# A change to a kernel

A Trainium2 kernel in Tile for eight cores. Each change is traced through the code before it is run; then its result is given, and at the end why.

## The inputs

From the reference program:

~~~python
kernel_name = 'mk_prb_d1_jaxref_r2_07ff84'
_drawn_inputs = setup_float32
def setup_float32(seed: int=0):
    np.random.seed(seed)
    _w = jnp.asarray
    def _L0_attn_setup():
        import jax, jax.numpy as jnp
        import numpy as np
        N_HEAD = 16
        Q_DIM = 64
        V_DIM = 64
        WINDOW = 129
        DIL = 1
        key = jax.random.key(0)
        ks = jax.random.split(key, 9)
        B, N, E = (1, 1024, 512)
        s = 0.02
        return {'x': jax.random.normal(ks[0], (B, N, E), jnp.float32), 'Wq': jax.random.normal(ks[1], (E, N_HEAD * Q_DIM), jnp.float32) * s, 'bq': jax.random.normal(ks[2], (N_HEAD * Q_DIM,), jnp.float32) * s, 'Wk': jax.random.normal(ks[3], (E, N_HEAD * Q_DIM), jnp.float32) * s, 'bk': jax.random.normal(ks[4], (N_HEAD * Q_DIM,), jnp.float32) * s, 'Wv': jax.random.normal(ks[5], (E, N_HEAD * V_DIM), jnp.float32) * s, 'bv': jax.random.normal(ks[6], (N_HEAD * V_DIM,), jnp.float32) * s, 'Wo': jax.random.normal(ks[7], (N_HEAD * V_DIM, E), jnp.float32) * s, 'bo': jax.random.normal(ks[8], (E,), jnp.float32) * s}
    _L0_attn_in = _L0_attn_setup()
    def _L0_ffn_setup():
        import jax, jax.numpy as jnp
        import numpy as np
        D_MODEL = 512
        M = 64
        INNER = 16
        key = jax.random.key(0)
        ks = jax.random.split(key, 9)
        def init(k, shape, fan_in):
            bound = 1.0 / np.sqrt(fan_in)
            return jax.random.uniform(k, shape, jnp.float32, -bound, bound)
        x = jax.random.normal(ks[0], (16, 2048, D_MODEL), dtype=jnp.float32)
        Win = init(ks[1], (D_MODEL, M), D_MODEL)
        bin_ = init(ks[2], (M,), D_MODEL)
        W1 = init(ks[3], (M, INNER), 1)
        b1 = init(ks[4], (M, INNER), 1)
        W2 = init(ks[5], (M, INNER), INNER)
        b2 = init(ks[6], (M,), INNER)
        Wout = init(ks[7], (M, D_MODEL), M)
        bout = init(ks[8], (D_MODEL,), M)
        return {'x': x, 'Win': Win, 'bin_': bin_, 'W1': W1, 'b1': b1, 'W2': W2, 'b2': b2, 'Wout': Wout, 'bout': bout}
    _L0_ffn_in = _L0_ffn_setup()
    _d = {'L0_attn_x': _L0_attn_in['x'], 'L0_attn_Wq': _L0_attn_in['Wq'], 'L0_attn_bq': _L0_attn_in['bq'], 'L0_attn_Wk': _L0_attn_in['Wk'], 'L0_attn_bk': _L0_attn_in['bk'], 'L0_attn_Wv': _L0_attn_in['Wv'], 'L0_attn_bv': _L0_attn_in['bv'], 'L0_attn_Wo': _L0_attn_in['Wo'], 'L0_attn_bo': _L0_attn_in['bo'], 'L0_ffn_Win': _L0_ffn_in['Win'], 'L0_ffn_bin_': _L0_ffn_in['bin_'], 'L0_ffn_W1': _L0_ffn_in['W1'], 'L0_ffn_b1': _L0_ffn_in['b1'], 'L0_ffn_W2': _L0_ffn_in['W2'], 'L0_ffn_b2': _L0_ffn_in['b2'], 'L0_ffn_Wout': _L0_ffn_in['Wout'], 'L0_ffn_bout': _L0_ffn_in['bout']}
    _x0 = _d['L0_attn_x']
    _d['L0_attn_x'] = jax.random.normal(jax.random.fold_in(jax.random.key(0), 1), (8, 1024, 512), dtype=_x0.dtype)
    del _x0
    return _d
def setup_float32(seed=0):
    import zlib
    import numpy as np
    out = dict(_drawn_inputs(seed))
    spreads = {}
    factors = {'L0_attn_bq': 25.596,
     'L0_attn_bk': 41.617,
     'L0_attn_bv': 4.228,
     'L0_attn_bo': 3.025,
     'L0_ffn_bin_': 8.0}
    for name, (base, spread) in spreads.items():
        noise = np.random.default_rng([zlib.crc32(name.encode()), seed]).standard_normal(out[name].shape)
        drawn = base * np.exp(spread * noise) if base else spread * noise
        out[name] = jnp.asarray(drawn.astype(out[name].dtype))
    for name, factor in factors.items():
        out[name] = (out[name] * factor).astype(out[name].dtype)
    return out
def setup_inputs():
    return {k: jnp.asarray(v).astype(jnp.bfloat16) for k, v in setup_float32(0).items()}
~~~

## The kernel

This version passes the check below.

~~~python
from contextlib import ExitStack
import concourse.bass as bass
import concourse.tile as tile
from concourse import mybir
from concourse.libnrt import PhysicalAddress, get_dma_mask_from_physical, logical_to_physical_core_id
from concourse.masks import make_identity
BF = mybir.dt.bfloat16
F32 = mybir.dt.float32
AF = mybir.ActivationFunctionType
ALU = mybir.AluOpType
AX = mybir.AxisListType
ENG = mybir.EngineType
def input_shard_spec():
    return {"L0_attn_x": (("core_a", "core_b", "hbm"), None, None)}
def root_of(arm):
    rank = arm.logical % 8
    return rank, logical_to_physical_core_id(arm.logical - rank, arm.node_id_4)
def kernel(tc, ins, outs):
    nc = tc.nc
    out = outs[0]
    g = {k.replace("L0_attn_", "").replace("L0_ffn_", ""): v for k, v in ins.items()}
    N, E = 1024, 512
    groups = [list(range(8))]
    nc.scalar.preload_act_table_set("natural_log_exp_and_others")
    with (
        tc.sbuf_pool(name="const", bufs=1) as cp,
        tc.sbuf_pool(name="work", bufs=2) as wp,
        tc.psum_pool(name="ps", bufs=2) as pp,
        ExitStack() as exits,
        ExitStack() as stack,
    ):
        x_sb = cp.tile([128, 8, E], BF, name="x_sb")
        wv = cp.tile([128, 4, 1024], BF, name="wv")
        wq = cp.tile([128, 4, 1024], BF, name="wq")
        wk = cp.tile([128, 4, 1024], BF, name="wk")
        wo = cp.tile([128, 8, E], BF, name="wo")
        win = cp.tile([128, 4, 64], BF, name="win")
        woa = cp.tile([128, E], BF, name="woa")
        wob = cp.tile([128, E], BF, name="wob")
        brow = cp.tile([32, 128], BF, name="brow")
        bcol = cp.tile([128, 32], F32, name="bcol")
        w12 = cp.tile([128, 3, 16], BF, name="w12")
        fcol = cp.tile([128, 2], BF, name="fcol")
        ident = cp.tile([128, 128], BF, name="ident")
        ones = cp.tile([128, 64], BF, name="ones")
        halves = cp.tile([128, 2], BF, name="halves")
        eps = cp.tile([128, 1], F32, name="eps")
        c768 = cp.tile([128, 1], F32, name="c768")
        xnT = cp.tile([128, 4, 64 + N], BF, name="xnT")
        V = cp.tile([128, 9, 1024], BF, name="V")
        qT = cp.tile([128, 8, N], BF, name="qT")
        kT = cp.tile([128, 8, 64 + N + 64], BF, name="kT")
        make_identity(nc, ident[:])
        nc.vector.memset(eps[:], 1e-5)
        nc.vector.memset(c768[:], 768.0)
        nc.vector.memset(ones[:], 1.0)
        nc.vector.memset(halves[:], 0.0)
        nc.vector.memset(halves[0:64, 0:1], 1.0)
        nc.vector.memset(halves[64:128, 1:2], 1.0)
        xv = g["x"][0].rearrange("(t p) e -> p t e", p=128)
        wr = {n: g[n][:, :].rearrange("(k p) f -> p k f", p=128) for n in ("Wv", "Wk", "Wq", "Wo", "Win")}
        dma, gdma = nc.sync.dma_start, nc.gpsimd.dma_start
        dma(out=x_sb[:, 0:1, :], in_=xv[:, 0:1, :])
        dma(out=x_sb[:, 1:2, :], in_=xv[:, 1:2, :])
        dma(out=wv[:, :, 0:512], in_=wr["Wv"][:, :, 0:512])
        dma(out=x_sb[:, 2:4, :], in_=xv[:, 2:4, :])
        dma(out=x_sb[:, 4:8, :], in_=xv[:, 4:8, :])
        dma(out=win[:], in_=wr["Win"])
        dma(out=wv[:, :, 512:], in_=wr["Wv"][:, :, 512:])
        dma(out=wk[:], in_=wr["Wk"])
        dma(out=wq[:], in_=wr["Wq"])
        def both(ap):
            return ap.unsqueeze(0).broadcast_to((2,) + tuple(ap.shape))
        for j, n in enumerate(("W1", "b1", "W2")):
            nc.scalar.dma_start(out=w12[:, j, :], in_=both(g[n][:, :]))
        for j, n in enumerate(("bin_", "b2")):
            gdma(out=fcol[:, j : j + 1], in_=both(g[n][:].unsqueeze(1)))
        for j, n in enumerate(("bq", "bk", "bv")):
            gdma(out=brow[8 * j : 8 * j + 8, :], in_=g[n][:].rearrange("(a b) -> a b", b=128))
        for j, n in enumerate(("bo", "bout")):
            gdma(out=brow[24 + 4 * j : 28 + 4 * j, :], in_=g[n][:].rearrange("(a b) -> a b", b=128))
        dma(out=wo[:], in_=wr["Wo"])
        dma(out=woa[0:64, :], in_=g["Wout"][:, :])
        dma(out=wob[64:128, :], in_=g["Wout"][:, :])
        nc.gpsimd.memset(V[0:64, 0, :], 0.0)
        nc.gpsimd.memset(V[64:128, 8, :], 0.0)
        nc.gpsimd.memset(kT[:, :, 0:64], 0.0)
        nc.gpsimd.memset(kT[:, :, 64 + N :], 0.0)
        nc.gpsimd.memset(woa[64:128, :], 0.0)
        nc.gpsimd.memset(wob[0:64, :], 0.0)
        bvT = cp.tile([128, 8], BF, name="bvT")
        bocol = cp.tile([128, 4], F32, name="bocol")
        ccol = cp.tile([128, 4], BF, name="ccol")
        crow = cp.tile([4, 128], BF, name="crow")
        C = cp.tile([128, 8, 8], F32, name="C")
        s_sb = cp.tile([128, 512], BF, name="s_sb")
        gacc = cp.tile([128, 512], F32, name="gacc")
        gT = cp.tile([128, 512], BF, name="gT")
        w12f = cp.tile([128, 3, 16], F32, name="w12f")
        gcon = cp.tile([128, 3], F32, name="gcon")
        gcb = cp.tile([128, 16], F32, name="gcb")
        cb = cp.tile([128, E], BF, name="cb")
        esum = cp.tile([128, 32], F32, name="esum")
        recv = cp.tile([128, 8, 7, E], BF, name="recv")
        xns = {}
        def stats(t):
            st = wp.tile([128, 6], F32, name="st", bufs=4)
            mv = wp.tile([128, 2], F32, name="mv", bufs=4)
            rs = wp.tile([128, 1], F32, name="rs", bufs=4)
            nc.vector.bn_stats(st[:], x_sb[:, t, :])
            nc.vector.bn_aggr(mv[:], st[:])
            nc.scalar.activation(rs[:], mv[:, 1:2], AF.Ln, bias=eps[:])
            nc.scalar.activation(rs[:], rs[:], AF.Exp, scale=-0.5)
            xns[t] = mv, rs
        wide = ones[:].unsqueeze(1).broadcast_to((128, 8, 64))
        def norm_tile(t, warm_ups=0):
            mv, rs = xns.pop(t)
            xn = wp.tile([128, E], BF, name="xn")
            nc.vector.tensor_scalar(xn[:], x_sb[:, t, :], mv[:, 0:1], rs[:], ALU.subtract, ALU.mult)
            pt = hp.tile([128, 4, 128], BF, name="pt", bufs=4)
            for _ in range(warm_ups):
                nc.tensor.matmul(warm[0:64, :], ones[:], wide, start=True, stop=True)
            for k in range(4):
                nc.tensor.transpose(pt[:, k, :], xn[:, k * 128 : (k + 1) * 128], ident[:])
            for k in range(4):
                nc.tensor.matmul(
                    segp[:, k, 2 * t : 2 * t + 2], xn[:, k * 128 : (k + 1) * 128], halves[:], start=True, stop=True
                )
            nc.scalar.copy(xnT[:, :, 64 + t * 128 : 192 + t * 128], pt[:])
            if t == 7:
                nc.scalar.copy(xnT[:, :, 0:64], pt[:, :, 64:128])
        def bias_cols():
            pb = pp.tile([128, 32], BF, name="pb", tag="mm")
            nc.tensor.transpose(pb[:], brow[:], ident[0:32, 0:32])
            nc.vector.tensor_copy(bcol[:], pb[:])
            nc.vector.tensor_copy(bvT[:], pb[:, 16:24])
            nc.vector.tensor_tensor(bocol[:], bcol[:, 24:28], bcol[:, 28:32], ALU.add)
        def v_half(t, c, copy):
            p = pp.tile([128, 512], F32, name="pv", tag="mm")
            for k in range(4):
                nc.tensor.matmul(
                    p[:], xnT[:, k, t * 128 : t * 128 + 128], wv[:, k, c * 512 : c * 512 + 512],
                    start=k == 0, stop=k == 3,
                )
            sl = slice(c * 512, c * 512 + 512)
            if t == 0:
                copy(V[0:64, 8, sl], p[0:64, :])
                copy(V[64:128, 0, sl], p[64:128, :])
            else:
                copy(V[:, t, sl], p[:])
        def outside_sums():
            seg = cp.tile([128, 4, 18], F32, name="seg")
            nc.vector.memset(seg[:], 0.0)
            nc.vector.tensor_copy(seg[:, :, 1:17], segp[:])
            tot = cp.tile([128, 4], F32, name="tot")
            nc.vector.tensor_reduce(tot[:], seg[:], AX.X, ALU.add)
            pair = cp.tile([128, 4, 9], F32, name="pairs")
            sp2 = seg[:].rearrange("p k (a b) -> p k a b", b=2)
            nc.vector.tensor_tensor(pair[:], sp2[:, :, :, 0], sp2[:, :, :, 1], ALU.add)
            win8 = cp.tile([128, 4, 8], F32, name="win8")
            nc.vector.tensor_tensor(win8[:], pair[:, :, 0:8], pair[:, :, 1:9], ALU.add)
            xo = cp.tile([128, 4, 8], BF, name="xo")
            nc.vector.tensor_tensor(xo[:], tot[:].unsqueeze(2).broadcast_to((128, 4, 8)), win8[:], ALU.subtract)
            return xo
        def outside_v(xo):
            pc = pp.tile([128, 8, 8], F32, name="pc", tag="mm")
            for u in range(8):
                for k in range(4):
                    nc.tensor.matmul(
                        pc[:, u, :], wv[:, k, u * 128 : u * 128 + 128], xo[:, k, :], start=k == 0, stop=k == 3
                    )
            nc.vector.tensor_copy(C[:], pc[:])
        def qk_tile(w, b0, dst, off, u, lo, n, act=False):
            p = pp.tile([128, 512], F32, name="pqk", tag="mm")
            for k in range(4):
                nc.tensor.matmul(
                    p[:, :n], w[:, k, u * 128 : u * 128 + 128], xnT[:, k, 64 + lo : 64 + lo + n],
                    start=k == 0, stop=k == 3,
                )
            d, b = dst[:, u, off + lo : off + lo + n], bcol[:, b0 + u : b0 + u + 1]
            if act:
                nc.scalar.activation(d, p[:, :n], AF.Identity, bias=b)
            else:
                nc.vector.tensor_scalar(d, p[:, :n], b, None, ALU.add)
        def qk_group(w, b0, dst, off, u0, nu, lo):
            n = 512 // nu
            p = pp.tile([128, nu, n], F32, name="pqg", tag="mm")
            for j in range(nu):
                for k in range(4):
                    c0 = (u0 + j) * 128
                    nc.tensor.matmul(
                        p[:, j, :], w[:, k, c0 : c0 + 128], xnT[:, k, 64 + lo : 64 + lo + n], start=k == 0, stop=k == 3
                    )
            b = bcol[:, b0 + u0 : b0 + u0 + nu].unsqueeze(2).broadcast_to((128, nu, n))
            nc.vector.tensor_tensor(dst[:, u0 : u0 + nu, off + lo : off + lo + n], p[:], b, ALU.add)
        def k_group(u0, nu, lo):
            qk_group(wk, 8, kT, 64, u0, nu, lo)
        def q_group(u0, nu, lo):
            qk_group(wq, 0, qT, 0, u0, nu, lo)
        def k_tile(u, lo, n, act=False):
            qk_tile(wk, 8, kT, 64, u, lo, n, act)
        def q_tile(u, lo, n, act=False):
            qk_tile(wq, 0, qT, 0, u, lo, n, act)
        def ffn_in():
            ps = pp.tile([128, 512], F32, name="ps", tag="mm")
            for k in range(4):
                for h in range(2):
                    nc.tensor.matmul(
                        ps[64 * h : 64 * h + 64, :], win[:, k, :], xnT[:, k, 64 + 512 * h : 576 + 512 * h],
                        start=k == 0, stop=k == 3, skip_group_check=True,
                    )
            nc.vector.tensor_copy(w12f[:], w12[:])
            nc.vector.tensor_scalar(w12f[:, 1, :], w12f[:, 1, :], -1.0, None, ALU.mult)
            nc.vector.tensor_copy(gcon[:, 0:2], fcol[:])
            nc.vector.tensor_tensor(gcb[:], w12[:, 1, :], w12[:, 2, :], ALU.mult)
            nc.vector.tensor_reduce(gcon[:, 2:3], gcb[:], AX.X, ALU.add)
            nc.vector.tensor_tensor(gcon[:, 2:3], gcon[:, 2:3], gcon[:, 1:2], ALU.add)
            nc.scalar.activation(s_sb[:], ps[:], AF.Identity, bias=gcon[:, 0:1])
        us = {}
        def ffn_unit(h):
            us[h] = wp.tile([128, 512], BF, name="uu")
            nc.vector.tensor_scalar(
                us[h][:], s_sb[:], w12f[:, 0, h : h + 1], w12f[:, 1, h : h + 1], ALU.mult, ALU.max
            )
        def ffn_hidden(h):
            if h < 15:
                ffn_unit(h + 1)
            uu = us.pop(h)
            if h == 0:
                nc.vector.tensor_scalar(gacc[:], uu[:], w12f[:, 2, 0:1], gcon[:, 2:3], ALU.mult, ALU.add)
            else:
                nc.vector.scalar_tensor_tensor(
                    (gT if h == 15 else gacc)[:], uu[:], w12f[:, 2, h : h + 1], gacc[:], ALU.mult, ALU.add
                )
        def consts():
            pk = pp.tile([128, 4], F32, name="pk", tag="mm")
            for k in range(4):
                for u in range(8):
                    nc.tensor.matmul(
                        pk[:, k : k + 1], wo[:, u, k * 128 : k * 128 + 128], bvT[:, u : u + 1],
                        start=u == 0, stop=u == 7,
                    )
            nc.vector.tensor_tensor(ccol[:], pk[:], bocol[:], ALU.add)
        def consts_row():
            pr = pp.tile([4, 128], BF, name="pr", tag="mm")
            nc.tensor.transpose(pr[:], ccol[:], ident[:])
            nc.vector.tensor_copy(crow[:], pr[:])
        def consts_all():
            p = pp.tile([128, E], F32, name="pcb", tag="mm")
            for k in range(4):
                nc.tensor.matmul(
                    p[:, k * 128 : k * 128 + 128], ident[0:4, k : k + 1].broadcast_to((4, 128)), crow[:],
                    start=True, stop=True,
                )
            nc.vector.tensor_copy(cb[:], p[:])
        def bias_x(t):
            nc.gpsimd.tensor_tensor(x_sb[:, t, :], x_sb[:, t, :], cb[:], ALU.add)
        est = {}
        def scores(un):
            i, h = divmod(un, 2)
            sp = pa.tile([128, 2, 2, 512], F32, name="sp")
            for vv in range(2):
                for v in range(2):
                    u = 4 * h + 2 * vv + v
                    for s in range(2):
                        for r in range(2):
                            nc.tensor.matmul(
                                sp[:, r, vv, (2 * v + s) * 128 : (2 * v + s) * 128 + 128],
                                kT[64 * r : 64 * r + 64, u, (i + s) * 128 : (i + s) * 128 + 128],
                                qT[64 * r : 64 * r + 64, u, i * 128 : i * 128 + 128],
                                start=True, stop=True,
                            )
            e = wp.tile([128, 2, 4, 2, 128], BF, name="e", bufs=4)
            for vv in range(2):
                nc.scalar.activation(
                    e[:, :, 2 * vv : 2 * vv + 2, :, :].rearrange("p r v s q -> p r (v s q)"), sp[:, :, vv, :],
                    AF.Exp, accum_out=esum[:, 2 * un + vv : 2 * un + vv + 1],
                )
            for r in range(2):
                for s in range(2):
                    sg = 1 - 2 * s
                    nc.gpsimd.affine_select(
                        e[:, r, :, s, :], e[:, r, :, s, :], pattern=[[0, 4], [-sg, 128]],
                        compare_op=ALU.is_ge, fill=1.0, base=0, channel_multiplier=sg,
                    )
            est[un] = e
        def both_pieces(un):
            ez = wp.tile([128, 2, 4, 128], BF, name="ez")
            e = est[un]
            nc.vector.tensor_tensor(ez[:], e[:, :, :, 0, :], e[:, :, :, 1, :], ALU.add)
            est[un] = e, ez
        aT = {}
        nums = {}
        def denominators(un):
            e, ez = est[un]
            zp = pa.tile([128, 4, 128], F32, name="zp")
            for r in range(2):
                nc.tensor.matmul(
                    zp[64 * r : 64 * r + 64, :, :], ones[:], ez[:, r, :, :], start=True, stop=True,
                    skip_group_check=True,
                )
            L = wp.tile([128, 512], F32, name="L")
            R = wp.tile([128, 4, 128], F32, name="R")
            nc.scalar.activation(L[:], zp[:].rearrange("p a b -> p (a b)"), AF.Ln, bias=c768[:])
            nc.scalar.activation(R[:].rearrange("p a b -> p (a b)"), L[:], AF.Exp, scale=-1.0)
            nums[un] = R
        def numerators(un):
            i, h = divmod(un, 2)
            e, _ = est.pop(un)
            num = pa.tile([128, 4, 128], F32, name="num", tag="sp" if un == 15 else "num")
            for j in range(4):
                for s in range(2):
                    for r in range(2):
                        c0 = (2 * (4 * h + j) + r) * 64
                        nc.tensor.matmul(
                            num[64 * r : 64 * r + 64, j, :], V[:, i + s, c0 : c0 + 64], e[:, r, j, s, :],
                            start=s == 0, stop=s == 1, skip_group_check=True,
                        )
            R = nums.pop(un)
            if h == 0:
                aT[i] = wp.tile([128, 8, 128], BF, name="aT")
            for j in range(4):
                u = 4 * h + j
                nc.vector.scalar_tensor_tensor(
                    aT[i][:, u, :], num[:, j, :], C[:, u, i : i + 1], R[:, j, :], ALU.add, ALU.mult
                )
        ot = {}
        def project(i, cols=((0, 512),)):
            wo_f = woa if i < 4 else wob
            o = wp.tile([128, E], BF, name="o", bufs=3)
            ps = []
            for c0, n in cols:
                p = pp.tile([128, 512], F32, name="po", tag="mm")
                nc.tensor.matmul(
                    p[:, :n], gT[:, (i % 4) * 128 : (i % 4) * 128 + 128], wo_f[:, c0 : c0 + n], start=True, stop=False
                )
                ps.append(p)
                for u in range(4):
                    nc.tensor.matmul(p[:, :n], aT[i][:, u, :], wo[:, u, c0 : c0 + n], start=False, stop=False)
            for p, (c0, n) in zip(ps, cols):
                for u in range(4, 8):
                    nc.tensor.matmul(p[:, :n], aT[i][:, u, :], wo[:, u, c0 : c0 + n], start=False, stop=u == 7)
                nc.vector.tensor_tensor(o[:, c0 : c0 + n], p[:, :n], x_sb[:, i, c0 : c0 + n], ALU.add)
            ot[i] = o
            aT.pop(i)
        def send(cc, i, c0=0, n=E, sem=None):
            rows, cols = slice(i * 128, i * 128 + 128), slice(c0, c0 + n)
            sem = cc.sems[i] if sem is None else sem
            o = ot[i]
            nc.sync.dma_start(out=out[0, rows, cols], in_=o[:, cols])
            for arm in tc.SwitchCoreId([ENG.Pool, ENG.SP], n=256):
                rank, root = root_of(arm)
                pa0 = PhysicalAddress.from_phys(root % 128, node_id=arm.node_id_4)
                if rank:
                    cc.remote_dma(
                        recv[:, i, rank - 1, cols], o[:, cols], remote_sem=sem, pid=pa0.pnc, routing_id=pa0.rid,
                        dma_engine_mask=get_dma_mask_from_physical(int(arm) % 128, root),
                    )
                else:
                    inc = 0
                    for r in range(1, 8):
                        src = logical_to_physical_core_id(arm.logical + r, arm.node_id_4)
                        inc += bin(get_dma_mask_from_physical(src, root)).count("1")
                    if i == 0:
                        cc.wait_entry_barrier(synchronizes=[recv[:]])
                    cc.wait_inc(sem, inc, acquire=[recv[:, i, :, cols]])
                    nc.sync.dma_start(
                        out=out[1:8, rows, cols].rearrange("b p e -> p b e"), in_=recv[:, i, :, cols]
                    )
        with tc.manual_schedule(engines={ENG.PE, ENG.SP, ENG.Pool, ENG.Activation, ENG.DVE}):
            hp = stack.enter_context(tc.psum_pool(name="pshead", bufs=1))
            segp = hp.tile([128, 4, 16], F32, name="segp")
            warm = hp.tile([128, 512], F32, name="warm")
            for _ in range(10):
                nc.tensor.matmul(warm[0:64, :], ones[:], wide, start=True, stop=True)
            vc = nc.scalar.copy
            stats(0)
            stats(1)
            norm_tile(0)
            norm_tile(1, 1)
            stats(2)
            stats(3)
            v_half(1, 0, vc)
            norm_tile(2, 1)
            norm_tile(3, 1)
            stats(4)
            v_half(2, 0, vc)
            stats(5)
            norm_tile(4)
            v_half(3, 0, vc)
            stats(6)
            norm_tile(5, 1)
            stats(7)
            norm_tile(6, 1)
            norm_tile(7, 1)
            v_half(4, 0, vc)
            ffn_in()
            v_half(0, 0, vc)
            ffn_unit(0)
            hidden = iter(range(16))
            bias_cols()
            for t in (1, 2, 3, 4, 0):
                v_half(t, 1, vc)
                ffn_hidden(next(hidden))
            for u in range(8):
                k_tile(u, 0, 512, True)
                ffn_hidden(next(hidden))
            xo = outside_sums()
            for u in range(5):
                q_tile(u, 0, 512, True)
                for h in [h for _, h in zip(range(1), hidden)]:
                    ffn_hidden(h)
            stack.close()
            pa = exits.enter_context(tc.psum_pool(name="psacc", bufs=1))
            scores(0)
            for u in range(5, 8):
                q_tile(u, 0, 512)
            outside_v(xo)
            scores(1)
            consts()
            both_pieces(0)
            def vs(t):
                return [lambda c=c: v_half(t, c, nc.vector.tensor_copy) for c in range(2)]
            def groups_of(f, lo, us, nu=2):
                return [lambda u=u: f(u, nu, lo) for u in us]
            v5, v6, v7 = vs(5), vs(6), vs(7)
            fill = (
                groups_of(k_group, 512, range(0, 8, 2)) + groups_of(q_group, 512, range(0, 8, 2))
                + groups_of(k_group, 768, (0, 2)) + v5[:1] + groups_of(k_group, 768, (4, 6)) + v5[1:]
                + groups_of(q_group, 768, (0,), 4) + v6[:1] + groups_of(q_group, 768, (4,), 4) + v6[1:]
                + groups_of(q_group, 896, (0,), 4) + v7[:1] + groups_of(q_group, 896, (4,), 4) + v7[1:]
            )
            amount = (1, 2, 1, 2, 1, 2, 1, 2, 1, 2, 2, 2, 2, 1, 0, 0)
            with tc.collective(replica_groups=groups, shared_outs=[recv[:]], sems=9) as cc:
                for p in range(16):
                    i, h = divmod(p, 2)
                    if p:
                        numerators(p - 1)
                    denominators(p)
                    if h == 1 and 1 <= i < 7:
                        send(cc, i - 1)
                    if p < 14:
                        scores(p + 2)
                    if p == 0:
                        consts_row()
                    for k in range(amount[p]):
                        fill.pop(0)()
                        if k == 0 and p < 15:
                            both_pieces(p + 1)
                    if p == 0:
                        consts_all()
                    if p < 8:
                        bias_x(p)
                    if p == 14:
                        both_pieces(p + 1)
                    if h == 0 and i >= 1:
                        project(i - 1)
                send(cc, 6)
                numerators(15)
                project(7, ((0, 256), (256, 256)))
                send(cc, 7, 0, 256)
                send(cc, 7, 256, 256, cc.sems[8])
~~~

## The check

Each version is built for the chip and then run in the instruction-level simulator with its race detector on. The run must end, and the outputs must be finite and agree with the reference within bounds. A version can fail by a data race, a semaphore race, a deadlock, NaN or inf, wrong values, a read of memory that it has not written, or a refusal by the build. The simulator fills memory that was never written with NaN and refuses most reads of bytes that still belong to an earlier tile. Tile gives a tile its slot at its first write; tiles of one tag take their slots in the order in which the code first writes them, while other ready work may be reordered; a deadlock over slots is found when the kernel is built.

## Change 1, to the kernel above

~~~diff
--- before.py
+++ after.py
@@ -343,30 +343,101 @@
                 nc.vector.tensor_tensor(o[:, c0 : c0 + n], p[:, :n], x_sb[:, i, c0 : c0 + n], ALU.add)
             ot[i] = o
             aT.pop(i)
-        def send(cc, i, c0=0, n=E, sem=None):
-            rows, cols = slice(i * 128, i * 128 + 128), slice(c0, c0 + n)
-            sem = cc.sems[i] if sem is None else sem
+        def send(cc, i, parts, first=False):
+            rows = slice(i * 128, i * 128 + 128)
             o = ot[i]
-            nc.sync.dma_start(out=out[0, rows, cols], in_=o[:, cols])
+            for c0, n, _ in parts:
+                nc.sync.dma_start(out=out[0, rows, c0 : c0 + n], in_=o[:, c0 : c0 + n])
             for arm in tc.SwitchCoreId([ENG.Pool, ENG.SP], n=256):
                 rank, root = root_of(arm)
                 pa0 = PhysicalAddress.from_phys(root % 128, node_id=arm.node_id_4)
-                if rank:
-                    cc.remote_dma(
-                        recv[:, i, rank - 1, cols], o[:, cols], remote_sem=sem, pid=pa0.pnc, routing_id=pa0.rid,
-                        dma_engine_mask=get_dma_mask_from_physical(int(arm) % 128, root),
-                    )
-                else:
-                    inc = 0
-                    for r in range(1, 8):
-                        src = logical_to_physical_core_id(arm.logical + r, arm.node_id_4)
-                        inc += bin(get_dma_mask_from_physical(src, root)).count("1")
-                    if i == 0:
-                        cc.wait_entry_barrier(synchronizes=[recv[:]])
-                    cc.wait_inc(sem, inc, acquire=[recv[:, i, :, cols]])
-                    nc.sync.dma_start(
-                        out=out[1:8, rows, cols].rearrange("b p e -> p b e"), in_=recv[:, i, :, cols]
-                    )
+                inc = 0
+                for r in range(1, 8):
+                    src = logical_to_physical_core_id(arm.logical - rank + r, arm.node_id_4)
+                    inc += bin(get_dma_mask_from_physical(src, root)).count("1")
+                if rank == 0 and first:
+                    cc.wait_entry_barrier(synchronizes=[recv[:]])
+                for c0, n, sem in parts:
+                    cols = slice(c0, c0 + n)
+                    if rank:
+                        cc.remote_dma(
+                            recv[:, i, rank - 1, cols], o[:, cols], remote_sem=sem, pid=pa0.pnc, routing_id=pa0.rid,
+                            dma_engine_mask=get_dma_mask_from_physical(int(arm) % 128, root),
+                        )
+                    else:
+                        cc.wait_inc(sem, inc, acquire=[recv[:, i, :, cols]])
+                        nc.sync.dma_start(
+                            out=out[1:8, rows, cols].rearrange("b p e -> p b e"), in_=recv[:, i, :, cols]
+                        )
+        okp = cp.tile([128, 32], F32, name="okp")
+        okm = cp.tile([128, 1], BF, name="okm")
+        bad = cp.tile([1, 16], F32, name="bad")
+        bads = cp.tile([1, 8, 16], F32, name="bads")
+        any_bad = cp.tile([1, 1], F32, name="any_bad")
+        redo = cp.tile([1, 1], mybir.dt.int32, name="redo")
+        def check_range():
+            nc.vector.tensor_scalar(okp[:], esum[:], 1e16, None, ALU.is_lt)
+            nc.vector.tensor_reduce(okm[:], okp[:], AX.X, ALU.min)
+            pf = pp.tile([1, 16], F32, name="pf", tag="mm")
+            nc.tensor.matmul(pf[:], okm[:], ones[:, 0:16], start=True, stop=True)
+            nc.vector.tensor_scalar(bad[:], pf[:], 127.5, None, ALU.is_lt)
+        def true_max_block(i, qp, qs):
+            aT[i] = wp.tile([128, 8, 128], BF, name="aT")
+            for u in range(8):
+                sc = wp.tile([128, 2, 256], F32, name="sc", tag="L")
+                for r in range(2):
+                    rr = slice(64 * r, 64 * r + 64)
+                    sp = qp.tile([128, 256], F32, name="sp", tag=f"s{r}")
+                    nc.tensor.matmul(
+                        sp[:], qT[rr, u, i * 128 : i * 128 + 128], kT[rr, u, i * 128 : i * 128 + 256],
+                        start=True, stop=True,
+                    )
+                    nc.vector.tensor_copy(sc[:, r, :], sp[:])
+                for sg, base in ((1, 0), (-1, 128)):
+                    nc.gpsimd.affine_select(
+                        sc[:], sc[:], pattern=[[0, 2], [sg, 256]], compare_op=ALU.is_ge, fill=0.0, base=base,
+                        channel_multiplier=-sg,
+                    )
+                nm = qs.tile([128, 2], F32, name="nm")
+                z = qs.tile([128, 2], F32, name="z")
+                w = qs.tile([128, 2], F32, name="w")
+                nc.vector.tensor_reduce(nm[:], sc[:], AX.X, ALU.max)
+                nc.vector.tensor_scalar(nm[:], nm[:], -1.0, None, ALU.mult)
+                for r in range(2):
+                    nc.scalar.activation(
+                        sc[:, r, :], sc[:, r, :], AF.Exp, bias=nm[:, r : r + 1], accum_out=z[:, r : r + 1]
+                    )
+                nc.scalar.activation(w[:], nm[:], AF.Exp)
+                nc.vector.scalar_tensor_tensor(z[:], w[:], 768.0, z[:], ALU.mult, ALU.add)
+                nc.vector.reciprocal(z[:], z[:])
+                nc.vector.tensor_tensor(w[:], w[:], z[:], ALU.mult)
+                P = wp.tile([128, 2, 2, 128], BF, name="P", tag="ez")
+                wr = wp.tile([128, 128], BF, name="wr", tag="uu")
+                for r in range(2):
+                    nc.vector.tensor_scalar(
+                        P[:, 0:2, r, :], sc[:, r, :].rearrange("p (s c) -> p s c", s=2), z[:, r : r + 1], None, ALU.mult
+                    )
+                    nc.vector.tensor_copy(
+                        wr[:, 64 * r : 64 * r + 64], w[:, r : r + 1].broadcast_to((128, 64))
+                    )
+                pt = qp.tile([128, 5, 128], BF, name="pt", tag="pt")
+                for s in range(2):
+                    for r in range(2):
+                        nc.tensor.transpose(pt[:, 2 * s + r, :], P[:, s, r, :], ident[:])
+                nc.tensor.transpose(pt[:, 4, :], wr[:], ident[:])
+                pT = wp.tile([128, 5, 128], BF, name="pT", tag="e", bufs=4)
+                nc.vector.tensor_copy(pT[:], pt[:])
+                num = qp.tile([128, 128], F32, name="num", tag="num")
+                for s in range(2):
+                    for r in range(2):
+                        c0 = (2 * u + r) * 64
+                        nc.tensor.matmul(
+                            num[64 * r : 64 * r + 64, :], V[:, i + s, c0 : c0 + 64], pT[:, 2 * s + r, :],
+                            start=s == 0, stop=s == 1, skip_group_check=True,
+                        )
+                nc.vector.scalar_tensor_tensor(
+                    aT[i][:, u, :], pT[:, 4, :], C[:, u, i : i + 1], num[:], ALU.mult, ALU.add
+                )
         with tc.manual_schedule(engines={ENG.PE, ENG.SP, ENG.Pool, ENG.Activation, ENG.DVE}):
             hp = stack.enter_context(tc.psum_pool(name="pshead", bufs=1))
             segp = hp.tile([128, 4, 16], F32, name="segp")
@@ -431,14 +502,14 @@
                 + groups_of(q_group, 896, (0,), 4) + v7[:1] + groups_of(q_group, 896, (4,), 4) + v7[1:]
             )
             amount = (1, 2, 1, 2, 1, 2, 1, 2, 1, 2, 2, 2, 2, 1, 0, 0)
-            with tc.collective(replica_groups=groups, shared_outs=[recv[:]], sems=9) as cc:
+            with tc.collective(replica_groups=groups, shared_outs=[recv[:], bads[:]], sems=10) as cc:
                 for p in range(16):
                     i, h = divmod(p, 2)
                     if p:
                         numerators(p - 1)
                     denominators(p)
                     if h == 1 and 1 <= i < 7:
-                        send(cc, i - 1)
+                        send(cc, i - 1, [(0, E, cc.sems[i - 1])], i == 1)
                     if p < 14:
                         scores(p + 2)
                     if p == 0:
@@ -455,8 +526,24 @@
                         both_pieces(p + 1)
                     if h == 0 and i >= 1:
                         project(i - 1)
-                send(cc, 6)
+                send(cc, 6, [(0, E, cc.sems[6])])
                 numerators(15)
+                check_range()
+                cc.remote_dma_broadcast_einops(bads[:], bad[:], remote_sem=cc.sems[9], repeat="R p f -> S p R f")
                 project(7, ((0, 256), (256, 256)))
-                send(cc, 7, 0, 256)
-                send(cc, 7, 256, 256, cc.sems[8])
+                send(cc, 7, [(0, 256, cc.sems[7]), (256, 256, cc.sems[8])])
+                cc.wait_inc(cc.sems[9], 16, acquire=[bads[:]])
+                nc.vector.tensor_reduce(any_bad[:], bads[:].rearrange("p a b -> p (a b)"), AX.X, ALU.max)
+                nc.vector.tensor_copy(redo[:], any_bad[:])
+        exits.close()
+        again = nc.values_load(redo[0:1, 0:1], min_val=0, max_val=1)
+        with tc.If(again > 0):
+            with (
+                tc.psum_pool(name="psagain", bufs=1) as qp,
+                tc.sbuf_pool(name="again", bufs=2) as qs,
+                tc.collective(replica_groups=groups, shared_outs=[recv[:]], sems=8) as cc,
+            ):
+                for i in range(8):
+                    true_max_block(i, qp, qs)
+                    project(i)
+                    send(cc, i, [(0, E, cc.sems[i])], i == 0)
~~~

### Trace

1. Hunks in order.
 - `send` takes `parts` and `first`. It issues the local `out[0]` DMAs, then one `SwitchCoreId` for all parts. `inc` is computed in every arm, and the entry-barrier wait is keyed to `first`.
 - New `cp` tiles: `okp`, `okm`, `bad`, `bads`, `any_bad`, `redo`.
 - New `check_range` uses a PSUM tile of tag `mm`. New `true_max_block` uses `wp` tags `aT`, `L`, `ez`, `uu`, `e`, and pools `qp` and `qs`.
 - The collective gains `bads[:]` and a tenth semaphore. Sends pass `cc.sems[...]` explicitly.
 - The tail gains a broadcast of `bad`, a wait of 16, a reduction to `redo`, `exits.close()`, a value load, and a `tc.If` holding a second collective.

2. `send` arithmetic. The old root arm used `arm.logical + r`; the new line uses `arm.logical - rank + r`. For rank 0 these are equal, so `inc` is unchanged. For rank 3, r=1..7 still names the seven non-root cores, and the value is unused there. The first call is at p=3 (i=1) with tile 0 and `i == 1` true, so `first` is set exactly once. Tiles 1 to 4 follow at p=5, 7, 9 and 11, tile 5 at p=13 (i=6, `i < 7`), then 6 and 7. Semaphores 0..6, then 7 and 8 for the two halves: same pairing as before.

3. Does merging the halves of tile 7 create a cycle? Root waits on `sems[7]`, copies `recv[:, 7, :, 0:256]`, then waits on `sems[8]`. Each sender issues both remote DMAs in that order, and none waits for root's copy. Distinct semaphores keep one half from satisfying the other's wait. The slices `o[:, 0:256]` and `o[:, 256:512]` are both written by `project(7, ...)` beforehand. Closed; only overlap is lost.

4. Space is tight, so bytes per partition are added.
 - `x_sb`, `wv`, `wq`, `wk`, `wo`: 40960. `win`, `woa`, `wob`: 2560. `brow` to `c768`: 880.
 - `xnT` 8704, `V` 18432, `qT` 16384, `kT` 18432: 61952.
 - `bvT` to `esum`: 6068. `recv` 57344. `seg` to `xo`: 640. Subtotal 170404.
 - `wp`: statistics 144, `xn` 2048, `uu` 2048, `e` 16384, `ez`, `L`, `R`, `aT` 4096 each, `o` 3072: 40080. Together 210484.
 - Rounding each tile to 32 bytes adds about 460, giving about 210944.
 - New: `okp` 128, `okm` 32, `bad` 64, `bads` 512, `any_bad` 32, `redo` 32: 800. `qs`: three tags, two slots, 32 bytes: 192. Total about 211936.
 The Trainium skill's SBUF page leaves about 208 KiB, that is 212992. About 1 KiB remains. The shared tags do not grow: `sc` is 2048 like `L`, `P` 1024 against 2048, `wr` 256 against 1024, `pT` 1280 against 4096.

5. PSUM. In the main phase `sp` takes four banks, `zp` one, `num` one and `mm` two: eight. `pf` joins `mm`. `exits.close()` frees six before `qp` opens. `qp` has `s0`, `s1`, `pt` and `num`, one bank each (`pt` is 1280 bytes). Four plus two fits.

6. `check_range`. `esum` has 32 columns; `scores(un)` writes `2 * un + vv` for un 0..15, so all 32 are written before the read. `okp` is 1 or 0, and the minimum of these goes to bf16 exactly. Could the builder refuse the bf16 reduction as low-precision? The operation is `ALU.min`, which sums nothing; the printed lines do not show the builder's test, so a small risk remains. The matmul has lhsT `okm` [128,1] and rhs [128,16], both bf16, and output [1,16]. A good core gives 128, and `128 < 127.5` is 0. `pf` has one PSUM read, by VectorE, which is legal.

7. Slots of `mm` near the tail: `project(6)` took one at p=14, then `pf`, then two `po` tiles in `project(7)`. The first `po` reuses the slot that the `project(6)` addition released; the second needs `pf` released by the `bad` line, which precedes it. `project(7)` allocates both `po` tiles before its additions, but `pf`'s reader is earlier still on the DVE queue. No cycle.

8. Broadcast. `bad` [1,16] goes to `bads` [1,8,16], one row per sender R. All 16 values of `bad` are written by the DVE compare, on which Tile can order the read. The wait is `cc.wait_inc(cc.sems[9], 16, acquire=[bads[:]])`. With eight senders, two increments each reach 16, consistent with sixteen engines split over eight destinations; the helper's body is left out. `sems[9]` has no other user, so no other increments can meet this wait.

9. Could a broadcast land before a peer has entered? `bads` is in `shared_outs`, and nothing earlier touches those bytes. Root's explicit barrier names only `recv[:]`, while the broadcast has no explicit barrier. Non-root `remote_dma` calls have none either, so sender-side readiness belongs to the collective's unseen code. No printed line shows a missing order.

10. Could the new wait hang? Every core issues the broadcast after `numerators(15)` and before its wait. Root's earlier waits, up to `sems[6]`, depend only on sends that other cores issue before their broadcasts. The wait for 16 comes after tile 7's send, which needs nothing from `bads`. Closed.

11. Decision. `tensor_reduce` over 128 values of `bads` gives 0 or 1, and the copy makes an int32. All cores hold the same eight rows, so all take the same branch and the second collective cannot be entered by some only. The bounds 0 and 1 hold.

12. Is the branch taken? q has standard deviation near 0.68 (weights 0.45, bias 0.51) and k near 0.95; over 64 terms a score has about 5. The threshold 1e16 is exp(36.8), about seven deviations. An extreme near 30 sums to about 1e13, so `redo` is expected to be 0.

13. The branch must still build, and be right if taken.
 - Row tiles write `s0` and `s1` in separate banks. The PSUM page requires row tiles not to share a bank at once; closed. The `num` halves are column tiles on different quadrants.
 - `kT[rr, u, i*128 : i*128+256]` ends at 1152 for i=7, the tile's width.
 - The selects keep c-p>=0 and p+128-c>=0: 129 keys. The other 127 get score 0, and 127+129+768 = 1024, the same convention as the main path.
 - Transposes are bf16 to bf16. GpSimd touches only SBUF `sc`. The last `scalar_tensor_tensor` reads one PSUM tensor, `num`; `pT` is in SBUF.
 - P's slice [128,2,128] matches the rearranged `sc`. `wr` is a local name and does not disturb the outer dictionary.

14. Reuse in the branch: `recv` and `out` are written again. `project` and the tile tags carry dependencies to the earlier readers, and the new collective lists `recv[:]` with root's barrier at i=0. `aT`, `o` and `x_sb` are in pools still open; `aT[i]` is rewritten before each `project(i)`.

15. No printed line gives a certain fault. The riskiest new access is the cross-core write of `bads`, closed by the 16-count wait with `acquire=[bads[:]]`, if the helper increments twice per sender. Remaining risks are a builder rule on the bf16 minimum or the conditional collective, and the 1 KiB space margin. The forecast is a pass.

Verdict before the run: it passes the check (chance of passing: 69 in 100).

### Result

The version passed the check.

## Why change 1 passed

A near version was refused by the build:

~~~text
AssertionError: In a pool, same tags must have the same bufs, align_bytes and offset, but bufs 2 != 4 or align_bytes 32 != 32 or offset None != None for e
~~~

From that version to this one:

~~~diff
--- before.py
+++ after.py
@@ -412,5 +412,5 @@
                 nc.vector.reciprocal(z[:], z[:])
                 nc.vector.tensor_tensor(w[:], w[:], z[:], ALU.mult)
-                P = wp.tile([128, 3, 2, 128], BF, name="P", tag="ez")
+                P = wp.tile([128, 2, 2, 128], BF, name="P", tag="ez")
                 wr = wp.tile([128, 128], BF, name="wr", tag="uu")
                 for r in range(2):
@@ -426,5 +426,5 @@
                         nc.tensor.transpose(pt[:, 2 * s + r, :], P[:, s, r, :], ident[:])
                 nc.tensor.transpose(pt[:, 4, :], wr[:], ident[:])
-                pT = wp.tile([128, 5, 128], BF, name="pT", tag="e")
+                pT = wp.tile([128, 5, 128], BF, name="pT", tag="e", bufs=4)
                 nc.vector.tensor_copy(pT[:], pt[:])
                 num = qp.tile([128, 128], F32, name="num", tag="num")
~~~

The build refused the near version at a borrowed tag of `wp` in `true_max_block`. The pool opens with `bufs=2`, but the tag `e` is made in `scores` with `bufs=4`. The near version wrote `tag="e"` without `bufs`, so the tile took 2, and the message states the rule: "same tags must have the same bufs", "bufs 2 != 4 ... for e". The line that keeps this version right is `pT = wp.tile([128, 5, 128], BF, name="pT", tag="e", bufs=4)`. The other borrowed tags, `L`, `ez`, `uu` and `aT`, were all made with the pool's default, so they need no argument. The near version's other differing line, the shape of `P`, is not named by the message; its 1536 bytes also fit the 2048 of `ez`.

The broadcast holds too. It uses `repeat=`, a push in which each of eight senders adds 2, so `cc.wait_inc(cc.sems[9], 16, acquire=[bads[:]])` announces the full count. The wait itself executes nothing; the `tensor_reduce` that reads `bads[:]` waits. All cores then read the same flags and choose alike. Whether this run entered `tc.If(again > 0)` is not shown.

On a chip. No chip run of this version is shown, and a pass in the simulator leaves that open.

The trace in hindsight. The forecast was right, but step 4 tested the shared tags only for size, "The shared tags do not grow", and passed over `bufs=4`, the refusal that the near version met. Step 8's guess of two increments per sender is confirmed by the tools' facts.

Step 3 is false in "Root waits on `sems[7]`, copies": the wait only declares, and the acquired copy waits. Step 10 leans on "Root's earlier waits" in the same way; those declarations hold no engine, and the copies that read the acquired parts of `recv` wait.

Step 7 stands: `pf` is the `mm` tile after the `po` of `project(6)`, so with two slots the first new `po` needs that addition and the second needs `pf` released.

The run settles the bf16 minimum and the space margin. Step 9 rested on unseen code.

To carry over. When a new tile borrows a tag of an existing pool, compare its `bufs`, explicit or the pool's default, with that of the tag's other tiles, besides checking the size. For a `repeat=` broadcast, check that the announced count is two per sender, or, with eight senders, 32 in all for a Shared destination.
